# A change to a kernel

A Trainium2 kernel in raw Bass. Each change is traced through the code before it is run; then its result is given, and at the end why.

## The inputs

From the reference program:

~~~python
kernel_name = 'mk_cond_seq_d4_seqx_r4_8f9353'
~~~

The reference program's inputs, by name, type and shape:

~~~text
x: float32 [8, 512, 256]
cond_2048: float32 [8, 512]
itok_S_0_1023: int32 [512]
mask_BxSx1_fk1: float32 [8, 512, 1]
mask_BxS_ff1: float32 [8, 512]
L0_cond_ln_w: float32 [256]
L0_cond_ln_b: float32 [256]
L0_cond_Wq: float32 [256, 256]
L0_cond_bq: float32 [256]
L0_cond_Wk: float32 [256, 256]
L0_cond_bk: float32 [256]
L0_cond_Wv: float32 [256, 256]
L0_cond_bv: float32 [256]
L0_cond_W_emb: float32 [512, 512]
L0_cond_b_emb: float32 [512]
L0_cond_ln2_w: float32 [256]
L0_cond_ln2_b: float32 [256]
L0_cond_W_out: float32 [256, 256]
L0_cond_b_out: float32 [256]
L1_cond_ln_g: float32 [256]
L1_cond_ln_b: float32 [256]
L1_cond_ada_w: float32 [768, 512]
L1_cond_ada_b: float32 [768]
L1_cond_in_proj_w: float32 [1024, 256]
L1_cond_conv_w: float32 [512, 4]
L1_cond_conv_b: float32 [512]
L1_cond_x_proj_w: float32 [96, 512]
L1_cond_dt_proj_w: float32 [512, 64]
L1_cond_dt_proj_b: float32 [512]
L1_cond_A_log: float32 [512, 16]
L1_cond_D_param: float32 [512]
L1_cond_out_proj_w: float32 [256, 512]
L2_cond_norm_w: float32 [256]
L2_cond_norm_b: float32 [256]
L2_cond_q_w: float32 [256, 256]
L2_cond_q_b: float32 [256]
L2_cond_k_w: float32 [256, 256]
L2_cond_k_b: float32 [256]
L2_cond_v_w: float32 [256, 256]
L2_cond_v_b: float32 [256]
L2_cond_emb_w: float32 [512, 512]
L2_cond_emb_b: float32 [512]
L2_cond_sb_norm_w: float32 [256]
L2_cond_sb_norm_b: float32 [256]
L2_cond_out_w: float32 [256, 256]
L2_cond_out_b: float32 [256]
L3_cond_W_ada: float32 [512, 768]
L3_cond_b_ada: float32 [768]
L3_cond_gamma: float32 [256]
L3_cond_beta: float32 [256]
L3_cond_W_in: float32 [256, 1024]
L3_cond_conv_w: float32 [512, 1, 4]
L3_cond_conv_b: float32 [512]
L3_cond_W_xp: float32 [512, 96]
L3_cond_W_dt: float32 [64, 512]
L3_cond_b_dt: float32 [512]
L3_cond_A_log: float32 [512, 16]
L3_cond_D_param: float32 [512]
L3_cond_W_out: float32 [512, 256]
~~~

## The kernel

This version passes the check below. Parts that the changes do not touch are left out, as marked.

~~~python
from contextlib import ExitStack
import numpy as np
import concourse.bass as bass
from concourse import mybir
F32 = mybir.dt.float32
I32 = mybir.dt.int32
BF16 = mybir.dt.bfloat16
ALU = mybir.AluOpType
ACT = mybir.ActivationFunctionType
AX = mybir.AxisListType
P = 128
B, T, D = 8, 512, 256
TB = T // P
DH = D // P
TE = 512
KE = TE // P
H0 = 8
W0 = D // H0
H2 = 16
W2 = D // H2
DI = 512
JB = DI // P
N = 16
R = 64
XD = R + 2 * N
# ... lines 26 to 31 stand in the diff
    [("L0_ln_w", DH), ("L0_ln_b", DH), ("L0_ln2_w", DH), ("L0_ln2_b", DH), ("L0_scale_b", DH), ("L0_shift_b", DH),
     ("L2_ln_w", DH), ("L2_ln_b", DH), ("L2_ln2_w", DH), ("L2_ln2_b", DH), ("L2_scale_b", DH), ("L2_shift_b", DH),
     ("L2_q_bias", DH), ("L2_k_bias", DH)]
    + [(f"L{l}_{n}", c) for l in (1, 3) for n, c in (
        ("ln_w", DH), ("ln_b", DH), ("shift_b", DH), ("scale_b", DH), ("conv_b", JB), ("dt_b", JB),
        ("D", JB), ("conv_w", JB * TAPS), ("A_log", JB * N))]
):
    VEC_LAYOUT[_name] = (_at, _n)
    _at += _n
NVEC = _at
ROWS = ["L0_bq", "L0_bk", "L0_bv", "L0_b_out", "L2_bv", "L2_b_out", "L1_gate_b", "L3_gate_b"]
COND_AT = {"L0": 0, "L2": 2 * D, "L1": 4 * D, "L3": 7 * D}
COND_W = 10 * D
STYLE = ("L0", "L1", "L2", "L3")
def vec(tile, name):
    a, n = VEC_LAYOUT[name]
    return tile[:, a:a + n]
class Chain:
    def __init__(self, eng, sem, per, b):
        self.eng, self.sem, self.per, self.base, self.n = eng, sem, per, b * per, 0
    def link(self, ins):
        ins.then_inc(self.sem, 1)
        self.n += 1
        self.eng.wait_ge(self.sem, self.base + self.n)
    def end(self):
        assert self.n == self.per, (self.n, self.per)
class Semaphores:
    def __init__(self, nc, ctx):
        self.nc, self.ctx, self.all = nc, ctx, []
    def __call__(self, name):
        self.all.append(self.ctx.enter_context(self.nc.semaphore(name)))
        return self.all[-1]
    def clear(self, name):
        with self.nc.Block(name) as block:
            @block.sync
            def _(sp):
                for s in self.all:
                    sp.sem_clear(s)
def linear_attention(nc, io, keep):
    with ExitStack() as ctx:
        sb = lambda name, shape: ctx.enter_context(nc.sbuf_tensor("l0_" + name, shape, F32))
        sems = Semaphores(nc, ctx)
        sem = lambda name: sems("l0_" + name)
        pb = lambda name: ctx.enter_context(nc.psum_tensor("l0_" + name, [P, 2, T], F32))
        vecs, ident, ones, eps, coef = (keep[k] for k in ("vecs", "ident", "ones", "eps", "coef"))
        hb = lambda name, shape: ctx.enter_context(nc.sbuf_tensor("l0_" + name, shape, BF16))
        row_stack, ones_b, k_left, k_right = hb("row_stack", [3, 4 * D]), hb("ones_b", [6, P]), hb("k_left", [6, D]), hb("k_right", [6, B, T])
        rows, row_rest, row_parts = sb("rows", [4, D]), sb("row_rest", [4, D]), hb("row_parts", [4, 3, D])
        mask_rest, mask_parts = sb("mask_rest", [B, T]), hb("mask_parts", [B, 3, T])
        cond_t, silu_c, cond_w = sb("cond_t", [P, KE, B]), sb("silu_c", [P, KE, B]), sb("cond_w", [P, KE, COND_W])
        cond_rows = sb("cond_rows", [B, 4, 2 * D])
        gate_b, one_b, gates = sb("gate_b", [1, 2 * D]), sb("one_b", [1, B]), sb("gates", [B, 2, D])
        raw, bias2 = sb("raw", [P, 4, 2 * DH, B]), sb("bias2", [P, 4, 2 * DH, B])
        w = sb("w", [P, DH, 4 * D])
        wq, wk, wv, wo = (w[:, :, i * D:(i + 1) * D] for i in range(4))
        mask_t = sb("mask_t", [P, B, TB])
        heads = sb("heads", [P, P])
        x_in = sb("x_in", [P, 2, TB, D])
        xn = sb("xn", [P, TB, D])
        xnT = sb("xnT", [P, DH, T])
        stats, moments, rstd = sb("stats", [P, TB, 6]), sb("moments", [P, TB, 2]), sb("rstd", [P, TB])
        stats2, moments2, rstd2 = sb("stats2", [P, TB, 6]), sb("moments2", [P, TB, 2]), sb("rstd2", [P, TB])
        q = sb("q", [P, TB * D])
        q_max, q_sum = sb("q_max", [P, TB * H0]), sb("q_sum", [P, TB * H0])
        k_exp = sb("k_exp", [P, DH, T])
        k_max, k_sum = sb("k_max", [P, DH]), sb("k_sum", [P, DH])
        k_tok = sb("k_tok", [P, TB, D])
        v = sb("v", [P, TB, D])
        qT = sb("qT", [P, DH, T])
        att = sb("att", [P, DH, P])
        yn = sb("yn", [P, TB, D])
        hT = sb("hT", [P, DH, T])
        res = sb("res", [P, 2, TB, D])
        ps_t, ps_q, ps_k, ps_v = pb("ps_t"), pb("ps_q"), pb("ps_k"), pb("ps_v")
# ... lines 106 to 139 left out
        with nc.Block("layer0") as block:
            @block.sync
            def _(sp):
                sp.dma_start(rows[:], io["rows"][:, 0:4 * D].rearrange("o (r d) -> (o r) d", d=D)).then_inc(rows_in, 16)
                sp.dma_start(x_in[:, 0, :, :], io["x"][0:T, :].rearrange("(k p) d -> p k d", p=P)).then_inc(x_ld[0], 16)
                sp.dma_start(vecs[:], io["vecs"]).then_inc(vecs_in, 16)
# ... lines 146 to 204 left out
            def _(dve):
# ... lines 206 to 225 left out
                def coefs(chain, name):
                    l = STYLE.index(name)
                    two = "2" if name in ("L0", "L2") else ""
                    bias, sbias = vec(vecs, name + "_scale_b"), vec(vecs, name + "_shift_b")
                    w, bb = vec(vecs, f"{name}_ln{two}_w"), vec(vecs, f"{name}_ln{two}_b")
                    v = turned_bank(name).rearrange("p (q b) -> p q b", b=B)
                    for h in range(DH):
                        last = dve.tensor_scalar(raw[:, l, h, :], v[:, h, :], bias[:, h:h + 1], 1.0, ALU.add, ALU.add)
                    chain.link(last)
                    for h in range(DH):
                        dve.tensor_scalar(raw[:, l, DH + h, :], v[:, DH + h, :], sbias[:, h:h + 1], None, ALU.add)
# ... lines 237 to 239 left out
                    for h in range(DH):
                        last = dve.tensor_tensor(coef[:, l, 1, h, :], bias2[:, l, h, :], raw[:, l, DH + h, :], ALU.add)
# ... lines 242 to 272 left out
                def result(b, p):
                    dve.wait_ge(o_mm, b + 1)
                    dve.wait_ge(res_free, b + 1)
                    dve.tensor_tensor(res[:, p, :, :].rearrange("p k d -> p (k d)"), ps_v[:].rearrange("p a c -> p (a c)"),
                                      x_in[:, p, :, :].rearrange("p k d -> p (k d)"), ALU.add).then_inc(res_ok, 1)
                def body(b, p, has_prev, has_next, loads):
# ... lines 279 to 295 left out
                    dve.tensor_reduce(q_sum[:], q3, AX.X, ALU.add).then_inc(qsum_ok, 1)
# ... lines 297 to 327 left out
            def _(act):
# ... lines 329 to 335 left out
                def ln_rstd(b, mom, mom_ok, out, step, ok):
# ... lines 337 to 339 left out
                    act.activation(out[:], out[:], ACT.Exp, scale=-0.5).then_inc(ok, 1)
                def silu(b):
                    act.wait_ge(yn_tr, b + 1)
                    for h in range(DH):
                        last = act.activation(hT[:, h, :], ps_t[:, h, :], ACT.Silu, scale=coef[:, 0, 0, h, bass.ds(b, 1)],
# ... lines 345 to 347 left out
                def body(b, p, has_prev, has_next):
# ... lines 349 to 351 left out
                    for h in range(DH):
                        last = act.activation(xnT[:, h, :], ps_t[:, h, :], ACT.Identity, scale=vec(vecs, "L0_ln_w")[:, h:h + 1],
                                              bias=vec(vecs, "L0_ln_b")[:, h:h + 1])
# ... lines 355 to 360 left out
                    act.activation(q[:], q[:], ACT.Exp).then_inc(q_exp, 1)
# ... lines 362 to 364 left out
                    for h in range(DH):
                        last = act.activation(k_exp[:, h, :], ps_k[:, h, :], ACT.Exp, bias=k_max[:, h:h + 1], accum_out=k_sum[:, h:h + 1])
# ... lines 367 to 374 left out
                    for t in range(TB):
                        last = act.activation(v[:, t, :], vv[:, t, :], ACT.Copy, scale=mask_t[:, bass.ds(b, 1), t])
# ... lines 377 to 392 left out
            def _(pe):
# ... lines 394 to 420 left out
                def project(bank, src, weight, bias):
                    for a in range(2):
                        pe.matmul(bank[:, a, :].rearrange("p (i d) -> p i d", d=D), ones_b[0:3, :], bias, start=True, stop=False, skip_group_check=True)
                        for i in range(2):
                            t = 2 * a + i
                            for k in range(DH):
                                last = pe.matmul(bank[:, a, i * D:(i + 1) * D], src[:, k, t * P:(t + 1) * P], weight[:, k, :], start=False,
# ... lines 428 to 517 left out
def mamba(nc, io, keep, layer, src, dst, gathered):
    pre = f"l{layer}_"
    L = f"L{layer}"
    li = STYLE.index(L)
    with ExitStack() as ctx:
# ... lines 523 to 525 left out
        vecs, ident, eps, coef = (keep[k] for k in ("vecs", "ident", "eps", "coef"))
# ... lines 527 to 533 left out
        work = sb("work", [P, JB, T])
# ... lines 535 to 537 left out
        dt_in = conv_in[:, :, TAPS - 1:]
# ... lines 539 to 564 left out
        dt_mm, dti_ok, ln_ok, dt_ok, du_ok, duT_tr, duT_ok = (
            sem("dt_mm"), sem("dti"), sem("ln"), sem("dt"), sem("du"), sem("duT_tr"), sem("duT"))
# ... lines 567 to 572 left out
        gate_ld, prep_v, ln_step, dt_exp, a_ok, dtr_ok, shift_ok, diag_ok, st_ok = (
            sem("gate_ld"), sem("prep_v"), sem("ln_step"), sem("dt_exp"), sem("a_ok"), sem("dtr"), sem("shift"), sem("diag_d"), sem("st"))
# ... lines 575 to 581 left out
        def bank(b, use, i=0):
            if not first(b):
                return misc[:]
            if use in ("x", "dt", "du"):
                return ps_y[:, i, :]
            if use == "xn":
                return ps_dbu[:, i, :]
            if use == "z":
                return (ps_dbu[:, 2, :], misc[:], ps_dbu[:, 0, :], ps_dbu[:, 1, :])[i]
            return ps_dbu[:, 2, :] if use == "xd" else misc[:]
# ... lines 592 to 600 left out
        with nc.Block(f"layer{layer}") as block:
            @block.sync
            def _(sp):
# ... lines 604 to 641 left out
                            y_store(b - 1, 1 - p, tp)
                    if has_prep:
                        sp.wait_ge(c_st, b * 16 + 32)
                        c_load(b + 1, 1 - p, 0)
                    if has_post:
                        out(b - 1)
                    if has_prep:
                        c_load(b + 1, 1 - p, 1)
                    gate_load(b, p)
                def y_store(b, p, tp):
                    sp.wait_ge(og_ok, b * OUT_PARTS + tp + 1)
                    sp.dma_start(y_dram[p][tp * 2 * P:(tp + 1) * 2 * P, :].rearrange("(k p) d -> p k d", p=P), og[:, tp, :, :]).then_inc(y_st, 16)
                sp.sem_inc(stored, 16)
                sp.sem_inc(y_st, 16)
                load_x(0)
                for tile, name in ((w_in, "w_in"), (w_x, "w_x"), (w_dt, "w_dt"), (w_out, "w_out")):
                    sp.dma_start(tile[:], io[f"{L}_{name}"]).then_inc(w_ld, 16)
                load_x(1)
                c_out(0, 0)
                sp.wait_ge(c_st, 16)
                c_load(0, 0, 0)
                c_load(0, 0, 1)
                batches(sp, body)
                res_load(B - 1)
                if gathered:
                    for tp in range(OUT_PARTS):
                        y_store(B - 1, (B - 1) % 2, tp)
                out(B - 1)
                sp.wait_ge(stored, 16 * B + 16)
            @block.scalar
            def _(act):
                act.preload_act_table_set(EXP_LN)
                act.activation(a_neg[:], vec(vecs, L + "_A_log"), ACT.Exp).then_inc(a_exp_ok, 1)
                act.wait_ge(a_ok, 1)
                def ln_rstd(b):
                    act.wait_ge(mom_ok, b + 1)
                    act.activation(rstd[:], moments[:, :, 1], ACT.Ln, bias=eps[:]).then_inc(ln_step, 1)
                    act.wait_ge(ln_step, b * 2 + 1)
                    act.activation(rstd[:], rstd[:], ACT.Exp, scale=-0.5).then_inc(ln_step, 1)
                    act.wait_ge(ln_step, b * 2 + 2)
                    act.activation(neg_rstd[:], rstd[:], ACT.Copy, scale=-1.0).then_inc(rstd_ok, 1)
                def ln_apply(b, part):
                    if part == 0:
                        act.wait_ge(shift_ok, b + 1)
                    for t in (2 * part, 2 * part + 1):
                        last = act.activation(x_in[:, t, :], x_in[:, t, :], ACT.Identity, scale=rstd[:, t:t + 1], bias=shift[:, t:t + 1])
                    if part:
                        last.then_inc(xn_ok, 1)
                def mod(b, half):
                    act.wait_ge(xn_tr, b * DH + half + 1)
                    act.activation(modT[:, half, :], bank(b, "xn", half), ACT.Identity, scale=coef[:, li, 0, half, bass.ds(b, 1)],
                                   bias=coef[:, li, 1, half, bass.ds(b, 1)]).then_inc(mod_ok, 1)
                def x_part(b, j):
                    act.wait_ge(in_mm, b * JB + j + 1)
                    act.activation(conv_in[:, j, TAPS - 1:], bank(b, "x", j), ACT.Copy).then_inc(xc_ok, 1)
                def z_part(b, p, t):
                    act.wait_ge(z_mm, b * TB + t + 1)
                    if t == 0:
                        if not early(b):
                            act.wait_ge(y_ok, b * JB - JB)
                    act.activation(z[:, p, t, :], bank(b, "z", t), ACT.Copy).then_inc(z_ok, 1)
                def silu_u(b):
                    act.wait_ge(conv_ok, b * JB + JB)
                    if not first(b):
                        act.wait_ge(sum_ok, b * UNITS - UNITS + JB + H_RING)
                    act.activation(u[:], work[:], ACT.Silu).then_inc(u_ok, 1)
                def silu_z(b, p):
                    act.wait_ge(z_ok, b * TB + TB)
                    act.activation(z[:, p, :, :], z[:, p, :, :], ACT.Silu).then_inc(zs_ok, 1)
                def turned(b, j):
                    act.wait_ge(y_tr, b * JB + j + 1)
                    act.activation(y[:, j, :], misc[:], ACT.Copy).then_inc(yd_ok, 1)
                def xd(b, p):
                    act.wait_ge(xd_mm, b + 1)
# ... lines 716 to 727 stand in the diff
                def du_tok(b, p, t):
                    act.wait_ge(duT_tr, b * TB + t + 1)
                    act.activation(duT[:, p, t, :], bank(b, "du", t), ACT.Copy).then_inc(duT_ok, 1)
# ... lines 731 to 737 stand in the diff
                        if s in (13, 14, 15, 16): z_part(b, p, s - 13)
                    elif s in (45, 47, 49, 51): z_part(b, p, (s - 45) // 2)
                    if s in (57, 59, 61, 63): du_tok(b, p, (s - 57) // 2)
                def far_step(s, b):
                    if s == 31: ln_rstd(b)
                    if s in (36, 37): ln_apply(b, s - 36)
                    if s in (53, 55): mod(b, (s - 53) // 2)
                def scale_rows(p, n, t):
                    return act.activation(dub[:, n % 2, t, :], duT[:, p, t, :], ACT.Copy, scale=b_tok[:, p, t, n:n + 1])
                def first_rows(b, p, t):
                    act.wait_ge(duT_ok, b * TB + t + 1)
                    if t == 0:
                        act.wait_ge(b_ok, b + 1)
                        if not first(b):
                            act.wait_ge(dbu_ok, b * UNITS - JB + CREDIT)
                    last = scale_rows(p, 0, t)
                    if t == TB - 1:
                        last.then_inc(dub_ok, 1)
                def body(b, p, has_post, has_prep, has_far):
                    act.wait_ge(dt_ok, b * JB + JB)
                    for s in range(UNITS):
                        n, j = s // JB, s % JB
                        act.wait_ge(scan_ok, b * UNITS + s + 1 - DA_RING + CREDIT)
                        act.activation(dA[:, s % DA_RING, :], dt[:, p, j, :], ACT.Exp, scale=a_neg[:, j * N + n:j * N + n + 1]).then_inc(da_ok, 1)
                        if n + 1 < N:
                            if j == 0:
                                act.wait_ge(dbu_ok, b * UNITS + n * JB + CREDIT)
                            last = scale_rows(p, n + 1, j)
                            if j == TB - 1:
                                last.then_inc(dub_ok, 1)
                        if has_post and s in (14, 16, 18, 20): turned(b - 1, (s - 14) // 2)
                        if s == 28:
                            if has_prep:
                                silu_u(b + 1)
                            silu_z(b, p)
                            act.preload_act_table_set(EXP_LN)
                        if has_far: far_step(s, b + 2)
                        if has_prep:
                            prep_step(s, b + 1, 1 - p)
                            if n + 1 == N: first_rows(b + 1, 1 - p, j)
                def opening():
                    ln_rstd(0)
                    for part in range(2):
                        ln_apply(0, part)
                    for half in range(DH):
                        mod(0, half)
                    for s in range(UNITS):
                        if s == 28:
                            silu_u(0)
                            act.preload_act_table_set(EXP_LN)
                        far_step(s, 1)
                        prep_step(s, 0, 0)
                    for t in range(TB):
                        first_rows(0, 0, t)
                opening()
                batches(act, body)
                for j in range(JB):
                    turned(B - 1, j)
            @block.vector
            def _(dve):
                dve.memset(conv_in[:, :, 0:TAPS - 1], 0.0).then_inc(pad_ok, 1)
                dve.sem_inc(scan_ok, CREDIT)
                dve.wait_ge(pad_ok, 1)
                dve.wait_ge(a_exp_ok, 1)
                dve.tensor_scalar(a_neg[:], a_neg[:], -1.0, None, ALU.mult).then_inc(a_ok, 1)
                for j in range(JB):
                    last = dve.tensor_scalar(diag_d[:, j, :], ident[:], vec(vecs, L + "_D")[:, j:j + 1], None, ALU.mult)
                last.then_inc(diag_ok, 1)
                def ln_stats(b, part):
                    if part == 0:
                        dve.wait_ge(x_ld, (b + 1) * 16 * x_loads)
                    for t in (2 * part, 2 * part + 1):
                        last = dve.bn_stats(stats[:, t, :], x_in[:, t, :])
                    if part:
                        last.then_inc(st_ok, 1)
                def ln_moments(b):
                    dve.wait_ge(st_ok, b + 1)
                    dve.sem_inc(passed_v, 1)
                    for t in range(TB):
                        last = dve.bn_aggr(moments[:, t, :], stats[:, t, :])
                    last.then_inc(mom_ok, 1)
                def tap(b, j, k):
                    wcol = VEC_LAYOUT[L + "_conv_w"][0] + j * TAPS
                    if k == 0:
                        dve.wait_ge(xc_ok, b * JB + j + 1)
                        if j == 0 and not first(b):
                            dve.wait_ge(dt_ok, b * JB)
                        dve.tensor_scalar(work[:, j, :], conv_in[:, j, 0:T], vecs[:, wcol:wcol + 1],
                                          vec(vecs, L + "_conv_b")[:, j:j + 1], ALU.mult, ALU.add).then_inc(prep_v, 1)
                    else:
                        dve.wait_ge(prep_v, b * PREP_V + j * (TAPS - 1) + k)
                        dve.scalar_tensor_tensor(work[:, j, :], conv_in[:, j, k:k + T], vecs[:, wcol + k:wcol + k + 1], work[:, j, :],
                                                 ALU.mult, ALU.add).then_inc(prep_v if k < TAPS - 1 else conv_ok, 1)
# ... lines 831 to 842 stand in the diff
                        dve.wait_ge(out_mm, b * OUT_PARTS + 1)
                        dve.wait_ge(zs_ok, b + 1)
                    dve.tensor_tensor(y[:, j, :].rearrange("p (t c) -> p t c", c=P), ps_y[:, j, :].rearrange("p (t c) -> p t c", c=P),
                                      z[:, p, :, j * P:(j + 1) * P], ALU.mult).then_inc(y_ok, 1)
                def out_gate(b, p, tp):
                    dve.wait_ge(out_mm, b * OUT_PARTS + tp + 2)
                    dve.wait_ge(res_ok, b * res_steps + CREDIT)
                    if tp == 0:
                        dve.wait_ge(gate_ld, b * 16 + 16)
                    dve.tensor_tensor(og[:, tp, :, :], misc[:].rearrange("p (k d) -> p k d", d=D),
                                      gate[:, p:p + 1, :].to_broadcast([P, 2, D]), ALU.mult).then_inc(og_ok, 1)
# ... lines 854 to 860 stand in the diff
                    if s == 27: ln_moments(b)
                def post_step(s, b, p):
                    if s in (24, 28): out_gate(b, p, (s - 24) // 4)
                def body(b, p, has_post, has_prep, has_far):
                    for s in range(UNITS):
                        if has_post:
                            post_step(s, b - 1, 1 - p)
                        dve.wait_ge(da_ok, b * UNITS + s + 1)
                        dve.wait_ge(dbu_ok, b * UNITS + s + 1 + CREDIT)
                        dve.wait_ge(sum_ok, b * UNITS + s + 1)
                        dve.tensor_tensor_scan(h[:, h_slot(s), :], dA[:, s % DA_RING, :], ps_dbu[:, dbu_slot(s), :],
                                               0.0, ALU.mult, ALU.add).then_inc(scan_ok, 1)
                        if has_post and s in (5, 6, 7, 8): y_gate(b - 1, 1 - p, s - 5)
                        if has_far:
                            far_step(s, b + 2)
                        if has_prep:
                            prep_step(s, b + 1, 1 - p)
                for part in range(2):
                    ln_stats(0, part)
                ln_moments(0)
                for s in range(UNITS):
                    far_step(s, 1)
                    prep_step(s, 0, 0)
                dve.wait_ge(w_ld, 16 * 4)
                batches(dve, body)
                for j in range(JB):
                    y_gate(B - 1, (B - 1) % 2, j)
                for s in range(UNITS):
                    post_step(s, B - 1, (B - 1) % 2)
            @block.gpsimd
            def _(pool):
                pool.sem_inc(hc_ok, CREDIT)
                pool.sem_inc(res_ok, CREDIT)
                if gathered:
                    pool.wait_ge(idx_ld, 32)
                def next_rows(b):
                    pool.wait_ge(xn_tr, b * DH)
                    pool.sem_inc(passed_p, 1)
                    pool.tensor_scalar(idx_x[:], idx_x[:], float(T), None, ALU.add).then_inc(idx_ok, 1)
                def gather_x(b, t):
                    if t == 0 and not first(b):
                        pool.wait_ge(idx_ok, b)
                        pool.sem_inc(passed_p, 1)
                    pool.indirect_dma_start(x_in[:, t, :], None, src[:, :], bass.IndirectOffsetOnAxis(ap=idx_x[:, t:t + 1], axis=0)).then_inc(x_ld, 16)
                def dt_u(b, p, j):
                    pool.wait_ge(dt_ok, b * JB + j + 1)
                    pool.tensor_tensor(dt_in[:, j, :], dt[:, p, j, :], u[:, j, :], ALU.mult).then_inc(du_ok, 1)
                def ln_shift(b):
                    pool.wait_ge(rstd_ok, b + 1)
                    pool.tensor_tensor(shift[:], moments[:, :, 0], neg_rstd[:], ALU.mult).then_inc(shift_ok, 1)
                def residual(b, tp):
                    pool.wait_ge(og_ok, b * OUT_PARTS + tp + 1)
                    if tp == 0:
                        pool.wait_ge(res_ld, b * 16 + 16)
                    pool.tensor_tensor(res[:, 2 * tp:2 * tp + 2, :], res[:, 2 * tp:2 * tp + 2, :], og[:, tp, :, :], ALU.add).then_inc(res_ok, 1)
                def gather_y(b, p, t):
                    if t == 0:
                        pool.wait_ge(y_st, b * OUT_PARTS * 16 + OUT_PARTS * 16 + 16)
                        pool.wait_ge(res_ok, b * OUT_PARTS + CREDIT)
                        pool.sem_inc(passed_p, 1)
                    pool.indirect_dma_start(y_rows[:, t, :], None, y_dram[p], bass.IndirectOffsetOnAxis(ap=idx[:, t:t + 1], axis=0)).then_inc(yr_ld, 16)
                def residual_rows(b, tp):
                    pool.wait_ge(yr_ld, (b * TB + TB) * 16)
                    if tp == 0:
                        pool.wait_ge(res_ld, b * 16 + 16)
                    pool.tensor_tensor(res[:, 2 * tp:2 * tp + 2, :], res[:, 2 * tp:2 * tp + 2, :], y_rows[:, 2 * tp:2 * tp + 2, :], ALU.add).then_inc(res_ok, 1)
                def body(b, p, has_post, has_prep, has_far):
                    for s in range(UNITS):
                        if gathered and has_far:
                            if s == 4: next_rows(b + 2)
                            if s in (6, 8, 10, 12): gather_x(b + 2, (s - 6) // 2)
                        if gathered and has_post:
                            if s in (40, 41, 42, 43): gather_y(b - 1, 1 - p, s - 40)
                            if s in (53, 58): residual_rows(b - 1, (s - 53) // 5)
                        if has_post:
                            if not gathered and s in (34, 37): residual(b - 1, (s - 34) // 3)
                        if has_far and s == 32: ln_shift(b + 2)
                        n, j = s // JB, s % JB
                        if s % (C_GROUP * JB) == 0:
                            g = n // C_GROUP
                            pool.wait_ge(c_ld[g % 2], b * 32 + (g // 2) * 16 + 16)
                        pool.wait_ge(scan_ok, b * UNITS + s + 1 + CREDIT)
                        pool.tensor_tensor(h[:, h_slot(s), :], h[:, h_slot(s), :], c_all[:, (n // C_GROUP) % 2, n % C_GROUP, :], ALU.mult).then_inc(hc_ok, 1)
                        if has_prep and s in (43, 45, 47, 49): dt_u(b + 1, 1 - p, (s - 43) // 2)
                if gathered:
                    for t in range(TB):
                        gather_x(0, t)
                ln_shift(0)
                if gathered:
                    next_rows(1)
                    for t in range(TB):
                        gather_x(1, t)
                ln_shift(1)
                for j in range(JB):
                    dt_u(0, 0, j)
                batches(pool, body)
                if gathered:
                    for t in range(TB):
                        gather_y(B - 1, (B - 1) % 2, t)
                    for tp in range(OUT_PARTS):
                        residual_rows(B - 1, tp)
                else:
                    for tp in range(OUT_PARTS):
                        residual(B - 1, tp)
            @block.tensor
            def _(pe):
                pe.sem_inc(dbu_ok, CREDIT)
                pe.sem_inc(sum_ok, H_RING)
                pe.sem_inc(out_mm, 1)
                def xn_half(b, half):
                    pe.wait_ge(xn_ok, b + 1)
                    if first(b):
                        pass
                    elif half:
                        pe.wait_ge(mod_ok, b * DH + 1)
                    else:
                        pe.wait_ge(z_ok, b * TB)
                        pe.wait_ge(b_ok, b)
                    for t in range(TB):
                        last = pe.transpose(bank(b, "xn", half)[:, t * P:(t + 1) * P], x_in[:, t, half * P:(half + 1) * P], ident[:])
                    last.then_inc(xn_tr, 1)
                def in_proj(b, e):
                    if e == 0:
                        pe.wait_ge(mod_ok, b * DH + DH)
                    elif not first(b):
                        pe.wait_ge(xc_ok, b * JB + e)
                    for k in range(DH):
                        last = pe.matmul(bank(b, "x", e), w_in[:, k, e * P:(e + 1) * P], modT[:, k, :], start=(k == 0), stop=(k == DH - 1))
                    last.then_inc(in_mm, 1)
                def z_proj(b, t):
                    if first(b):
                        pass
                    elif t == 0:
                        pe.wait_ge(dtr_ok, b * JB + JB)
                    else:
                        pe.wait_ge(z_ok, b * TB + t)
                    for k in range(DH):
                        last = pe.matmul(bank(b, "z", t), modT[:, k, t * P:(t + 1) * P], w_in[:, k, DI:2 * DI], start=(k == 0), stop=(k == DH - 1))
                    last.then_inc(z_mm, 1)
                def y_turn(b, j, x_too):
                    pe.wait_ge(y_ok, b * JB + j + 1)
                    if j:
                        pe.wait_ge(yd_ok, b * JB + j)
                    elif x_too:
                        pe.wait_ge(xc_ok, (b + 2) * JB + JB)
                    elif isinstance(b, int) and b == B - 1:
                        pe.wait_ge(og_ok, b * OUT_PARTS)
                    else:
                        pe.wait_ge(duT_ok, (b + 1) * TB + TB)
                    for t in range(TB):
                        last = pe.transpose(misc[:, t * P:(t + 1) * P], y[:, j, t * P:(t + 1) * P], ident[:])
                    last.then_inc(y_tr, 1)
                def x_proj(b, half, after_post):
                    if half == 0:
                        pe.wait_ge(u_ok, b + 1)
                        if first(b):
                            pe.wait_ge(z_ok, 1)
                        if after_post:
                            pe.wait_ge(og_ok, b * OUT_PARTS - OUT_PARTS)
                        else:
                            pe.wait_ge(xc_ok, b * JB + JB)
                    for k in (2 * half, 2 * half + 1):
                        last = pe.matmul(bank(b, "xd")[0:XD, :], w_x[:, k, :], u[:, k, :], start=(k == 0), stop=(k == JB - 1), skip_group_check=True)
                    if half:
                        last.then_inc(xd_mm, 1)
                def b_turn(b, p):
                    pe.wait_ge(xd_ok, b + 1)
                    for t in range(TB):
                        last = pe.transpose(misc[:, t * XD:(t + 1) * XD], x_dbl[:, p, t * P:(t + 1) * P], ident[0:XD, 0:XD])
                    last.then_inc(b_tr, 1)
                def dt_proj(b, p, j):
                    if first(b):
                        pass
                    elif j == 0:
                        pe.wait_ge(b_ok, b + 1)
                    else:
                        pe.wait_ge(dtr_ok, b * JB + j)
                    pe.matmul(bank(b, "dt", j), w_dt[:, j * P:(j + 1) * P], x_dbl[0:R, p, :], start=True, stop=True).then_inc(dt_mm, 1)
                def du_turn(b, t, before_far):
                    pe.wait_ge(du_ok, b * JB + JB)
                    if first(b):
                        pass
                    elif t:
                        pe.wait_ge(duT_ok, b * TB + t)
                    elif before_far:
                        pe.wait_ge(mod_ok, (b + 1) * DH + DH)
                    else:
                        pe.wait_ge(z_ok, b * TB + TB)
                    for j in range(JB):
                        last = pe.transpose(bank(b, "du", t)[:, j * P:(j + 1) * P], dt_in[:, j, t * P:(t + 1) * P], ident[:])
                    last.then_inc(duT_tr, 1)
                def out_proj(b, t):
                    tp, i = t // 2, t % 2
                    if i:
                        pass
                    elif tp:
                        pe.wait_ge(og_ok, b * OUT_PARTS + tp)
                    else:
                        pe.wait_ge(yd_ok, b * JB + JB)
                    for k in range(JB):
                        last = pe.matmul(misc[:, i * D:(i + 1) * D], y[:, k, t * P:(t + 1) * P], w_out[:, k, :], start=(k == 0), stop=(k == JB - 1),
                                         skip_group_check=True)
                    if i:
                        last.then_inc(out_mm, 1)
                def prep_step(s, b, p, after_post, before_far):
                    if s in (1, 4, 7, 10): in_proj(b, (s - 1) // 3)
                    if first(b):
                        if s in (11, 12, 13, 14): z_proj(b, s - 11)
                    elif s in (44, 46, 48, 50): z_proj(b, (s - 44) // 2)
                    if s in (30, 31): x_proj(b, s - 30, after_post)
                    if s == 34: b_turn(b, p)
                    if s in (36, 38, 40, 42): dt_proj(b, p, (s - 36) // 2)
                    if s in (56, 58, 60, 62): du_turn(b, (s - 56) // 2, before_far)
                def far_step(s, b):
                    if s in (52, 54): xn_half(b, (s - 52) // 2)
                def skip_term(b, j):
                    if not first(b):
                        pe.wait_ge(y_ok, b * JB - JB + j + 1)
                    elif j == 0:
                        pe.wait_ge(diag_ok, 1)
                    for t in range(TB):
                        pe.matmul(ps_y[:, j, t * P:(t + 1) * P], u[:, j, t * P:(t + 1) * P], diag_d[:, j, :], start=(t == 0), stop=False,
                                  skip_group_check=True)
                def sum_states(b, s):
                    n, j = s // JB, s % JB
                    if n == 0:
                        skip_term(b, j)
                    pe.wait_ge(hc_ok, b * UNITS + s + 1 + CREDIT)
                    for t in range(TB):
                        last = pe.matmul(ps_y[:, j, t * P:(t + 1) * P], h[:, h_slot(s), t * P:(t + 1) * P], ident[:], is_transpose=True,
                                         start=False, stop=(n == N - 1), skip_group_check=True)
                    last.then_inc(sum_ok, 1)
                def body(b, p, has_post, has_prep, has_far):
                    for s in range(UNITS):
                        n, j = s // JB, s % JB
                        if s >= SUM_LAG:
                            sum_states(b, s - SUM_LAG)
                        elif has_post:
                            sum_states(b - 1, UNITS - SUM_LAG + s)
                        if j == 0:
                            pe.wait_ge(dub_ok, b * N + n + 1)
                        pe.wait_ge(scan_ok, b * UNITS + s + 1 - dbu_back(s) + CREDIT)
                        for t in range(TB):
                            last = pe.transpose(ps_dbu[:, dbu_slot(s), t * P:(t + 1) * P], dub[:, n % 2, t, j * P:(j + 1) * P], ident[:])
                        last.then_inc(dbu_ok, 1)
                        if has_post and s in (13, 15, 17, 19):
                            y_turn(b - 1, (s - 13) // 2, has_prep)
                        if has_post and s in (21, 22, 25, 26):
                            out_proj(b - 1, (21, 22, 25, 26).index(s))
                        if has_far:
                            far_step(s, b + 2)
                        if has_prep:
                            prep_step(s, b + 1, 1 - p, has_post, has_far)
                for half in range(DH):
                    xn_half(0, half)
# ... lines 1116 to 1140 left out
def softmax_attention(nc, io, keep):
    with ExitStack() as ctx:
# ... lines 1143 to 1145 left out
        vecs, ident, ones, eps, coef = (keep[k] for k in ("vecs", "ident", "ones", "eps", "coef"))
# ... lines 1147 to 1209 left out
        with nc.Block("layer2") as block:
# ... lines 1211 to 1326 left out
            def _(dve):
# ... lines 1328 to 1348 left out
                def split(b, i, g):
                    n = b * 2 * DH + i * DH + g + 1
                    bias = vec(vecs, "L2_q_bias" if i == 0 else "L2_k_bias")[:, g:g + 1]
# ... lines 1352 to 1354 left out
                    dve.scalar_tensor_tensor(rest[:, g, :], halves[g][:], bias, parts[:, i, 0, g, :], ALU.add, ALU.subtract).then_inc(rest_ok, 1)
# ... lines 1356 to 1402 left out
                def result(b, t):
                    dve.wait_ge(o_mm, b * OUT + t + 1)
                    dve.wait_ge(res_ld, b * 16 + 16)
                    dve.tensor_tensor(res[:, 2 * t:2 * t + 2, :], halves[t][:].rearrange("p (k d) -> p k d", d=D), res[:, 2 * t:2 * t + 2, :], ALU.add).then_inc(res_ok, 1)
# ... lines 1407 to 1486 left out
            def _(act):
                act.preload_act_table_set(EXP_LN)
                act.sem_inc(exp_ok, RING)
                def ln_rstd(b, mom, mom_sem, out, step, ok):
# ... lines 1491 to 1493 left out
                    act.activation(out[:], out[:], ACT.Exp, scale=-0.5).then_inc(ok, 1)
                def xnT_half(b, h):
                    act.wait_ge(xn_tr, b * DH + h + 1)
                    act.activation(xnT[:, h, :], halves[h][:], ACT.Identity, scale=vec(vecs, "L2_ln_w")[:, h:h + 1],
                                   bias=vec(vecs, "L2_ln_b")[:, h:h + 1]).then_inc(xnT_ok, 1)
                def first_part(b, i, g):
# ... lines 1500 to 1502 left out
                    act.activation(parts[:, i, 0, g, :], halves[g][:], ACT.Identity, bias=vec(vecs, "L2_q_bias" if i == 0 else "L2_k_bias")[:, g:g + 1]).then_inc(p1_ok, 1)
                def v_part(b, p, h):
# ... lines 1505 to 1507 left out
                    for t in (2 * h, 2 * h + 1):
                        last = act.activation(v[:, p, t, :, 0:W2], halves[h][:, (t % 2) * D:(t % 2 + 1) * D].rearrange("p (h c) -> p h c", c=W2), ACT.Copy,
                                              scale=mask_t[:, bass.ds(b, 1), t])
                    last.then_inc(v_ok, 1)
                def silu_half(b, h):
                    act.wait_ge(yn_tr, b * DH + h + 1)
                    act.activation(hT[:, h, :], halves[h][:], ACT.Silu, scale=coef[:, 2, 0, h, bass.ds(b, 1)],
# ... lines 1515 to 1524 left out
                def run(b, p, has_post, has_next, has_after):
                    n = 0
                    for i in range(2 * HALF_USES):
                        pair, t = i // TB, i % TB
                        for half in range(2):
# ... lines 1530 to 1532 left out
                            act.activation(probs[:, pair % GH, half, t, :], ring[:, n % RING, :], ACT.Exp).then_inc(exp_ok, 1)
# ... lines 1534 to 1569 left out
            def _(pe):
                reader = {}
                def take(bank, ok, value):
                    if bank.name in reader:
                        pe.wait_ge(*reader[bank.name])
                    reader[bank.name] = (ok, value)
# ... lines 1576 to 1592 left out
                def tokens(bank, src, weight, bias, t):
                    if t % 2 == 0:
                        pe.matmul(bank[:].rearrange("p (i d) -> p i d", d=D), ones_b[:], bias_pair(bias), start=True, stop=False, skip_group_check=True)
                    for k in range(DH):
                        last = pe.matmul(bank[:, (t % 2) * D:(t % 2 + 1) * D], src[:, k, t * P:(t + 1) * P], weight[:, k, :], start=False,
# ... lines 1598 to 1728 left out
def build(nc, io):
    with ExitStack() as ctx:
        sb = lambda name, shape: ctx.enter_context(nc.sbuf_tensor(name, shape, F32))
        keep = {
            "vecs": sb("vecs", [P, NVEC]),
# ... lines 1734 to 1748 left out
def _layout(i):
    f = {k: np.asarray(v) for k, v in i.items()}
    vecs = np.zeros((P, NVEC), np.float32)
    def put(name, a):
        c, n = VEC_LAYOUT[name]
        vecs[:, c:c + n] = a
# ... lines 1755 to 1764 left out
    for l, (g, bb, ab, db) in m.items():
        c = f"L{l}_cond_"
        put(f"L{l}_ln_w", _halves(f[c + g], DH))
        put(f"L{l}_ln_b", _halves(f[c + bb], DH))
        put(f"L{l}_shift_b", _halves(f[c + ab][:D], DH))
        put(f"L{l}_scale_b", _halves(f[c + ab][D:2 * D], DH))
        put(f"L{l}_conv_b", _halves(f[c + "conv_b"], JB))
        put(f"L{l}_dt_b", _halves(f[c + db], JB))
        put(f"L{l}_D", _halves(f[c + "D_param"], JB))
        put(f"L{l}_conv_w", _blocks(f[c + "conv_w"].reshape(DI, TAPS)).reshape(P, JB * TAPS))
        put(f"L{l}_A_log", _blocks(f[c + "A_log"]).reshape(P, JB * N))
# ... lines 1776 to 1778 left out
    out = {
# ... lines 1780 to 1782 left out
        "vecs": vecs,
# ... lines 1784 to 1817 left out
~~~

## The check

Each version is built for the chip and then run in the instruction-level simulator with its race detector on. The run must end, and the outputs must be finite and agree with the reference within bounds. A version can fail by a data race, a semaphore race, a deadlock, NaN or inf, wrong values, a read of memory that it has not written, or a refusal by the build. The simulator fills memory that was never written with NaN and refuses most reads of bytes that still belong to an earlier tile.

## Change 1, to the kernel above

~~~diff
--- before.py
+++ after.py
@@ -26,6 +26,7 @@
 TAPS = 4
 EPS = 1e-5
 MASKED = 1000000.0
+SOFT_TOP = 20.0
 VEC_LAYOUT = {}
 _at = 0
 for _name, _n in (
@@ -716,12 +717,9 @@
                     if not early(b):
                         act.wait_ge(c_st, b * 16 - 16)
                     act.activation(x_dbl[:, p, :], bank(b, "xd")[0:XD, :], ACT.Copy).then_inc(xd_ok, 1)
-                def softplus_abs(b, j):
-                    act.wait_ge(dtr_ok, b * JB + j + 1)
-                    act.activation(work[:, j, :], dt_in[:, j, :], ACT.Abs).then_inc(dti_ok, 1)
                 def softplus_exp(b, j):
                     act.wait_ge(dti_ok, b * JB + j + 1)
-                    act.activation(work[:, j, :], work[:, j, :], ACT.Exp, scale=-1.0).then_inc(dt_exp, 1)
+                    act.activation(work[:, j, :], work[:, j, :], ACT.Exp).then_inc(dt_exp, 1)
                 def softplus_log(b, j):
                     act.wait_ge(dt_exp, b * JB + j + 1)
                     act.activation(work[:, j, :], work[:, j, :], ACT.Ln, bias=1.0).then_inc(ln_ok, 1)
@@ -731,7 +729,6 @@
                 def prep_step(s, b, p):
                     if s in (3, 6, 9, 12): x_part(b, (s - 3) // 3)
                     if s == 33: xd(b, p)
-                    if s in (40, 42, 44, 46): softplus_abs(b, (s - 40) // 2)
                     if s in (41, 43, 45, 47): softplus_exp(b, (s - 41) // 2)
                     if s in (42, 44, 46, 48): softplus_log(b, (s - 42) // 2)
                     if first(b):
@@ -831,12 +828,14 @@
                 def b_copy(b, p):
                     dve.wait_ge(b_tr, b + 1)
                     dve.tensor_copy(b_tok[:, p, :, :], misc[:, 0:TB * XD].rearrange("p (t c) -> p t c", c=XD)[:, :, R:R + N]).then_inc(b_ok, 1)
+                def dt_low(b, j):
+                    dve.wait_ge(dt_mm, b * JB + j + 1)
+                    dve.tensor_scalar(work[:, j, :], bank(b, "dt", j), vec(vecs, L + "_dt_b")[:, j:j + 1], SOFT_TOP, ALU.add, ALU.min).then_inc(dti_ok, 1)
                 def dt_raw(b, j):
-                    dve.wait_ge(dt_mm, b * JB + j + 1)
                     dve.tensor_scalar(dt_in[:, j, :], bank(b, "dt", j), vec(vecs, L + "_dt_b")[:, j:j + 1], None, ALU.add).then_inc(dtr_ok, 1)
                 def softplus_sum(b, p, j):
                     dve.wait_ge(ln_ok, b * JB + j + 1)
-                    dve.scalar_tensor_tensor(dt[:, p, j, :], dt_in[:, j, :], 0.0, work[:, j, :], ALU.max, ALU.add).then_inc(dt_ok, 1)
+                    dve.scalar_tensor_tensor(dt[:, p, j, :], dt_in[:, j, :], 0.0, work[:, j, :], ALU.add, ALU.max).then_inc(dt_ok, 1)
                 def y_gate(b, p, j):
                     dve.wait_ge(sum_ok, b * UNITS + UNITS - JB + j + 1 + H_RING)
                     if j == 0:
@@ -854,7 +853,9 @@
                 def prep_step(s, b, p):
                     if 9 <= s < 9 + JB * TAPS: tap(b, (s - 9) // TAPS, (s - 9) % TAPS)
                     if s == 34: b_copy(b, p)
-                    if s in (36, 38, 40, 42): dt_raw(b, (s - 36) // 2)
+                    if s in (36, 38, 40, 42):
+                        dt_low(b, (s - 36) // 2)
+                        dt_raw(b, (s - 36) // 2)
                     if s in (43, 45, 47, 49): softplus_sum(b, p, (s - 43) // 2)
                 def far_step(s, b):
                     if s in (25, 26): ln_stats(b, s - 25)
~~~

### Trace

1. The diff, hunk by hunk.
- `SOFT_TOP = 20.0` is a new constant.
- ACT: `softplus_abs` is gone. It waited on `dtr_ok`, read `dt_in`, wrote `work` and incremented `dti_ok`. `softplus_exp` loses `scale=-1.0`.
- ACT `prep_step`: the calls at s = 40, 42, 44, 46 are gone.
- DVE: the new `dt_low` waits on `dt_mm`, reads bank(b, "dt", j), writes `work[:, j, :]` and increments `dti_ok`. `dt_raw` loses its own wait. `softplus_sum` changes from max/add to add/max.
- DVE `prep_step`: at s = 36, 38, 40, 42 the calls are `dt_low` and then `dt_raw`.

2. Arithmetic. `work` = min(x+bias, 20), then exp (at most about 4.85e8), then Ln with bias 1.0. This is softplus up to 20. The final line is (dt_in + 0.0) max work. Since softplus(x) ≥ x, the max gives softplus below 20 and x above it, where softplus(x) − x is about 2e-9. For x = -30 the exp is near 0, the Ln is near 0 and the max is near 0. No overflow appears and the values are right.

3. Operands. `dt_low` is a `tensor_scalar` with one PSUM input, a [P,1] SBUF scalar and the immediate 20.0, writing fp32 to SBUF. The PSUM page permits one PSUM tensor input on VectorE. The allocations are unchanged. Legal.

4. Does DVE now overwrite `work` while ACT `silu_u` still reads it? `silu_u` ends with `.then_inc(u_ok, 1)`. PE `x_proj` has `pe.wait_ge(u_ok, b + 1)`, then come xd_mm, ACT `xd`, `xd_ok`, `b_turn` with `pe.wait_ge(xd_ok, b + 1)`, and later on PE `dt_proj`, which increments `dt_mm`. `dt_low` waits for `dt_mm >= b*JB+j+1`. The chain holds for b = 0 too, because `b_turn` has no exception for the first batch. The taps' own writes of `work` lie before `conv_ok`, which `silu_u` waited for. Closed.

5. Can PE refill the dt bank while `dt_low` reads it? For b > 0 the bank is `misc`, and for j > 0 `dt_proj(j)` waits for `dtr_ok >= b*JB+j`. That increment sits on `dt_raw`, the later of the two reads on the strict-FIFO DVE queue, so both are over. For b = 0 each j has its own `ps_y[:, j, :]`. `dt_raw` has no wait of its own, but the wait in `dt_low` stands just ahead of it on the same queue. Closed.

6. Counts. `dti_ok` gets one increment per (b, j), now from DVE only. `softplus_exp` waits for b*4+j+1. For b=0, j=0 it is 1, and for b=7, j=3 it is 32. `dtr_ok` is still raised once per j. For deadlock: ACT s=41 needs `dt_low(0)` from DVE s=36, and DVE s=43 needs ACT s=42. This is the old pattern with one link fewer. No cycle.

7. The removed block carried a wait: `act.wait_ge(dtr_ok, b * JB + j + 1)`. What did it order? `softplus_sum` on DVE reads `dt_in[:, j, :]`, which `dt_raw` on DVE writes. The old route was dt_raw, dtr_ok, abs on ACT, dti_ok, exp, dt_exp, Ln, ln_ok, softplus_sum. In the new route `dti_ok` comes from `dt_low(j)`, which is issued before `dt_raw(j)`. So `ln_ok >= b*4+j+1` proves `dt_low(j)` complete, and everything ahead of it (up to `dt_raw(j-1)`), but not `dt_raw(j)`. The VectorE page states that a same-engine read after write is not made safe by the DRAIN and needs a semaphore. Another ordering must be sought.

8. A middle batch, b = 3. For j = 0, PE `dt_proj(3, p, 1)` waits `dtr_ok >= 13`, which is dt_raw(3,0). It raises `dt_mm` to 14, and `dt_low(3,1)` waits for 14 at DVE s=38, before `softplus_sum(3,0)` at s=43. So j = 0, 1, 2 are covered. For j = 3, PE `z_proj(3,0)` at s=44 waits `dtr_ok >= 16` and raises `z_mm`. ACT `z_part(0)` at s=45 waits for that `z_mm`, and ACT runs `softplus_log(3)` at s=48 after it. So `ln_ok = 16` covers dt_raw(3,3), and `softplus_sum(3,3)` waits for it. Later batches are ordered indirectly.

9. The first batch, b = 0, in the opening. `dt_proj` has `if first(b): pass`, so `dt_mm` carries no `dtr_ok`. `z_proj` runs at s = 11 to 14, without a `dtr_ok` wait and ahead of the dt work. `z_part` runs at s = 13 to 16. The definition of `first` is left out, but `bank` and the schedule treat it as the opening batch.
DVE order, with waits:
- s=36: wait dt_mm 1, low0, raw0
- s=38: wait dt_mm 2, low1, raw1
- s=40: wait dt_mm 3, low2, raw2
- s=42: wait dt_mm 4, low3, raw3
- s=43: wait ln_ok 1, sum0
- s=45, 47, 49: wait ln_ok 2, 3, 4, then sum1, sum2, sum3

10. Does any of those waits carry raw(j)? ln_ok 1 comes from log0 at ACT s=42, behind exp0, which waits for dti_ok 1, which is low0. ACT exp1 (dti_ok 2) is at s=43, after log0, so it does not help. For j=3, ln_ok 4 reaches dti_ok 4, which is low3, and raw3 is issued after low3. The opening has no scans, and DVE `far_step` is active only at 25 to 27. ACT `far_step` at 36 and 37 waits for `shift_ok`, from Pool through `rstd_ok`, with no `dtr_ok`. The PE waits on `dtr_ok` all lie in branches that are not first. So sum(0, j) reads `dt_in[:, j, :]` with no semaphore path from raw(0, j).

11. Does distance save it? The VectorE page says one intervening DVE op removes the stale read on silicon, and raw3 is followed by other instructions. That is timing, not a recorded ordering. The surrounding code puts a semaphore between each such same-engine pair: `prep_v` between taps, `st_ok` before `bn_aggr`, `ln_step` on ACT. A race detector built on semaphores would see this pair as open.

12. Other new accesses. sum reads `work` after ln_ok: ordered. Pool `dt_u` overwrites `dt_in` after `dt_ok`, which covers raw and sum: ordered. The next batch's `dt_low` write of `work` follows taps that waited on `dt_ok`: ordered.

13. Weighing. Values, legality, counts and liveness hold. One fault stands: in the opening batch, the read of `dt_in` by `softplus_sum` lost its ordering after the write by `dt_raw`, since `dtr_ok` is no longer waited on there. It is present on every schedule of the first Mamba layer's opening. The forecast is a data race on `dt_in`; the doubt is whether the detector accepts queue order for this pair.

Verdict before the run: it fails with a data race (chance of passing: 10 in 100).

### Result

The version failed with a data race.

~~~text
RaceCondition: Single-core race (core 0)
READ(l1_conv_in) without proper synchronization with prior op WRITE(l1_conv_in) which is DVE instruction #370, but this READ is only synchronized with DVE instructions through #369.
Prior Instruction I-3699 : DVE TensorScalarPtr out=[dt.float32@l1_conv_in_set+3:[[2060, 128], [1, 512]]] in=[dt.float32@l1_ps_y_set:[[2048, 128], [1, 512]], dt.float32@vecs_set+40:[[228, 128], [1, 1]]] op0=AluOpType.add reverse0=False op1=AluOpType.bypass reverse1=False apply_transpose=False is_tensor_scalar_addr=False is_scalar_tensor_tensor=False is_tensor_tensor_scan=False negate_second_output=False  update:S[l1_dtr]++1
Current Instruction I-3710 : DVE TensorScalarPtr wait:S[l1_ln]>=1 out=[dt.float32@l1_dt_set:[[4096, 128], [1, 512]]] in=[dt.float32@l1_conv_in_set+3:[[2060, 128], [1, 512]], 0, dt.float32@l1_work_set:[[2048, 128], [1, 512]]] op0=AluOpType.add reverse0=False op1=AluOpType.max reverse1=False apply_transpose=False is_tensor_scalar_addr=False is_scalar_tensor_tensor=True is_tensor_tensor_scan=False negate_second_output=False  update:S[l1_dt]++1
~~~

## Trying a fix

Step 10 found it: #370, I-3699, is `dt_raw(0, 0)`; I-3710 is its `softplus_sum`, whose `S[l1_ln]>=1` reaches only #369, `dt_low(0, 0)`. Let the sum wait for `dtr_ok` itself; swapping the pair alone would leave the `misc` read by `dt_low` outside `dtr_ok`.

~~~diff
--- before.py
+++ after.py
@@ -836,4 +836,5 @@
                 def softplus_sum(b, p, j):
                     dve.wait_ge(ln_ok, b * JB + j + 1)
+                    dve.wait_ge(dtr_ok, b * JB + j + 1)
                     dve.scalar_tensor_tensor(dt[:, p, j, :], dt_in[:, j, :], 0.0, work[:, j, :], ALU.add, ALU.max).then_inc(dt_ok, 1)
                 def y_gate(b, p, j):
~~~

`dtr_ok` at b * JB + j + 1 counts `dt_raw(b, j)`, so each sum is ordered after its write of `dt_in` in every batch. All four raws are issued before the first sum, so no deadlock arises. Later uncounted increments come from the same DVE queue, as they did under the removed ACT wait. `dt_ok` again covers the `ps_y` reads before `du_turn`. The remaining doubt is a hidden fault or the accuracy of the new softplus. Chance of passing: 93 in 100.

The patched version passed the check.

The run confirms the patched version within the check; it was not run on a chip. The patch cures the fault and keeps the change whole. By step 8, later batches already had this order, so there the wait is spare. Mending `softplus_exp` with a `dtr_ok` wait would also close the path. The forecast says "`dt_ok` again covers the `ps_y` reads"; it already did, as each sum follows them on the DVE queue.

## Why change 1 failed

The VectorE page of the Trainium skill states that the DRAIN does not make a DVE read after a DVE write safe. For such a pair the check asks for a semaphore path from the write to the read, direct or through other engines, or an explicit drain between them; queue order is not enough for it. Before the change, the wait in `softplus_abs` carried that order through ACT to the sum.

On a chip, the page reports that one intervening DVE op removes the stale read, and six stand between `dt_raw(0)` and `softplus_sum(0)`, three between `dt_raw(3)` and `softplus_sum(3)`. Harm is therefore unlikely; not run.

The trace in hindsight. Steps 7, 9 and 10 decided it.

One slip, without effect, is in step 10: "ACT `far_step` at 36 and 37 waits for `shift_ok`". Only s = 36 does, since `ln_apply` waits under `if part == 0`.

Step 9 rested on the left-out definition of `first`; the bank named in the message confirms it for the opening. The closing doubt of step 13, whether queue order satisfies the detector, is settled: it does not. Step 8, the indirect ordering of later batches, recounts correctly (13, 14, 16), but neither the message nor the run of the patched version tests it alone.

To carry over. When a stage on another engine is removed and its signal moves to a new instruction, check that the new signal is raised at or after every write the final reader needs, or that another wait carries that order, including in the first batch, where waits are skipped.
